# A change to a kernel

A Trainium2 kernel in Tile for eight cores. Each change is traced through the code before it is run; then its result is given, and at the end why.

## The inputs

From the reference program:

~~~python
kernel_name = 'mk_prb_d1_jaxref_r4_0bb327'
_drawn_inputs = setup_float32
def setup_float32(seed: int=0):
    np.random.seed(seed)
    _w = jnp.asarray
    def _L0_attn_setup():
        import jax, jax.numpy as jnp
        import numpy as np
        H = 16
        SEG = 512
        DIL = 8
        BLOCK_M = 64
        key = jax.random.key(0)
        k1, k2, k3 = jax.random.split(key, 3)
        B, M, D = (2, 2048, 256)
        x = jax.random.normal(k1, (B, M, D), dtype=jnp.float32)
        Wqkv = jax.random.normal(k2, (3 * D, D), dtype=jnp.float32) * 0.02
        Wout = jax.random.normal(k3, (D, D), dtype=jnp.float32) * 0.02
        return {'x': x, 'Wqkv': Wqkv, 'Wout': Wout}
    _L0_attn_in = _L0_attn_setup()
    def _L0_ffn_setup():
        import jax, jax.numpy as jnp
        import numpy as np
        HIDDEN = 256
        INTER = 1024
        key = jax.random.key(0)
        k1, k2, k3, k4, k5 = jax.random.split(key, 5)
        hidden_states = jax.random.normal(k1, (4, 512, HIDDEN), dtype=jnp.float32)
        W1 = jax.random.normal(k2, (HIDDEN, INTER), dtype=jnp.float32) * (1.0 / np.sqrt(HIDDEN))
        b1 = jax.random.normal(k3, (INTER,), dtype=jnp.float32) * 0.02
        W2 = jax.random.normal(k4, (INTER, HIDDEN), dtype=jnp.float32) * (1.0 / np.sqrt(INTER))
        b2 = jax.random.normal(k5, (HIDDEN,), dtype=jnp.float32) * 0.02
        return {'hidden_states': hidden_states, 'W1': W1, 'b1': b1, 'W2': W2, 'b2': b2}
    _L0_ffn_in = _L0_ffn_setup()
    _d = {'L0_attn_x': _L0_attn_in['x'], 'L0_attn_Wqkv': _L0_attn_in['Wqkv'], 'L0_attn_Wout': _L0_attn_in['Wout'], 'L0_ffn_W1': _L0_ffn_in['W1'], 'L0_ffn_b1': _L0_ffn_in['b1'], 'L0_ffn_W2': _L0_ffn_in['W2'], 'L0_ffn_b2': _L0_ffn_in['b2']}
    _x0 = _d['L0_attn_x']
    _d['L0_attn_x'] = jax.random.normal(jax.random.fold_in(jax.random.key(0), 1), (16, 1024, 256), dtype=_x0.dtype)
    del _x0
    return _d
def setup_float32(seed=0):
    import zlib
    import numpy as np
    out = dict(_drawn_inputs(seed))
    spreads = {}
    factors = {'L0_attn_Wqkv': 5.357, 'L0_attn_Wout': 5.332, 'L0_ffn_b1': 4.93, 'L0_ffn_b2': 3.541}
    for name, (base, spread) in spreads.items():
        noise = np.random.default_rng([zlib.crc32(name.encode()), seed]).standard_normal(out[name].shape)
        drawn = base * np.exp(spread * noise) if base else spread * noise
        out[name] = jnp.asarray(drawn.astype(out[name].dtype))
    for name, factor in factors.items():
        out[name] = (out[name] * factor).astype(out[name].dtype)
    return out
def setup_inputs():
    return {k: jnp.asarray(v).astype(jnp.bfloat16) for k, v in setup_float32(0).items()}
~~~

## The kernel

This version passes the check below.

~~~python
import numpy as np
import ml_dtypes
import concourse.bass as bass
import concourse.tile as tile
from concourse import mybir
from concourse.libnrt import ArmIdentity, get_dma_mask_from_physical
BF = mybir.dt.bfloat16
F32 = mybir.dt.float32
ACT = mybir.ActivationFunctionType
ALU = mybir.AluOpType
AX = mybir.AxisListType
NSEG = 4
NJ = 4
D = 256
INTER = 1024
PA = {ArmIdentity(k, n=128).logical: ArmIdentity(k, n=128).pa for k in range(128)}
ORDER = """
vbd:G warm:A bn_0_0:D bn_0_2:D rs_0_0:A wqt_0:P0 xn_0_0:D rs_0_2:A xn_0_1:D wqe_0:A xt_0_0:P1
xn_0_3:D xn_0_2:D bn_1_0:D xte_0_0:A xt_0_1:P2 wqt_1:P3 xte_0_1:A wqe_1:A qq_0_1:P0 b1t:P1
qq_0_0:P2 rs_1_0:G b1e:D qqe_0_1:A bn_2_0:D f1_0_7:P3 qqe_0_0:A kk_0:P1 f1_0_0:P0 kke_0:A
f1_0_2:P2 xn_1_3:G f1e_0_7:A sc_0_1_0:P0 xn_1_2:D sc_0_0_1:P1 f1e_0_0:A xn_1_0:D wot:P1
mx_0_1_0:D f1_0_6:P3 xn_1_1:G f1e_0_2:A f1_0_5:P0 f1e_0_6:A f1_0_1:P2 mx_0_0_1:D rs_2_0:G
f1e_0_5:A xt_1:P3 f1e_0_1:A vv_0:P0 sb_0_1_0:D xte_1:A xn_2_1:G f1_0_4:P2 sb_0_0_1:D vve_0:A
sc_0_0_0:P0 woe:A xn_2_3:G kk_1:P3 f1_0_3:P0 f1e_0_4:A kke_1:D sc_0_1_1:P1 mx_0_0_0:D f1e_0_3:A
xn_2_2:G qq_1_0:P1 ex_0_1_0:A f1_1_7:P3 mx_0_1_1:D f1_1_3:P2 xn_2_0:G f1e_1_7:A f1_1_2:P0
qqe_1_0:A sb_0_0_0:D f1_1_6:P3 f1e_1_2:A rd_3_0:G xt_2:P1 f1e_1_6:A rd_0_2:G bn_3_0:D f1_1_4:P0
xte_2:A kb_1:G f1_1_0:P3 rd_0_0:G sc_1_0_1:P0 f1e_1_3:A sb_0_1_1:D f1_2_0:P1 rd_2_2:G f1e_1_4:A
qq_1_1:P2 rd_0_3:G f1e_2_0:A f1_2_6:P0 mx_1_0_1:D rd_0_1:G f1e_1_0:A kk_2:P1 sc_1_0_0:P1
rs_3_0:G qqe_1_1:A f1_1_1:P3 f1e_2_6:D kke_2:A ex_0_1_1:A f1_2_4:P2 mx_1_0_0:D xk_1:G qq_2_0:P1
f1e_1_1:A f2_0_0_0:P0 xk_2:G sb_1_0_1:D qqe_2_0:A f1_2_2:P3 f1e_2_4:A rd_1_2:G f2_0_1_0:P
ex_0_0_0:A sb_1_0_0:D xn_3_0:G ad_0_1:P1 sc_1_1_1:P0 ln_0_1:A an_0_1:P2 mx_1_1_1:D xn_3_3:G
sc_1_1_0:P1 re_0_1:A vv_1:P1 f1e_2_2:A f2_0_0_1:P mx_1_1_0:D rd_1_1:G f2_0_1_1:P vve_1:A
ex_0_0_1:A rd_3_1:G f1_2_5:P3 nm_0_1:D qq_2_1:P1 kb_2:G f1e_2_5:A sb_1_1_0:D ad_0_0:P2 xn_3_1:G
qqe_2_1:A f2_0_2_0:P3 ln_0_0:A sb_1_1_1:D an_0_0:P1 xn_3_2:G re_0_0:A f1_1_5:P2 ex_1_0_0:A
nm_0_0:D sc_2_1_1:P1 sc_2_1_0:P0 rd_2_1:G f2_0_3_0:P mx_2_1_0:D f1e_1_5:A xt_3:P1 rd_3_2:G
ex_1_1_1:A op_0_0:P rd_1_3:G f1_2_3:P2 mx_2_1_1:D xte_3:A rd_3_3:G op_0_1:P op_0_2:P op_0_3:P
rd_1_0:G fi_0_0:D f2_0_2_1:P f1e_2_3:A rd_2_3:G sb_2_1_0:D kk_3:P1 ex_1_1_0:A f1_2_1:P0 rd_2_0:G
qq_3_1:P2 kke_3:A sb_2_1_1:D f2_0_3_1:P f1e_2_1:A kb_3:G f1_3_1:P1 ex_1_0_1:A xk_3:G fi_0_1:D
sc_2_0_0:P0 sc_2_0_1:P1 qqe_3_1:A ad_1_1:P0 mx_2_0_0:D ad_1_0:P3 ln_1_1:A f2_1_2_0:P2 f1e_3_1:A
f2_1_3_0:P mx_2_0_1:D ln_1_0:A f1_3_2:P0 re_1_1:A f2_1_0_0:P1 sb_2_0_0:D f1e_3_2:A qq_3_0:P3
f2_1_2_1:P sb_2_0_1:D qqe_3_0:A an_1_1:P0 re_1_0:A an_1_0:P3 ex_2_1_1:A sc_3_0_1:P0 nm_1_1:D
sc_3_1_1:P1 f2_1_1_0:P nm_1_0:D ex_2_1_0:A vv_3:P0 mx_3_1_1:D f2_1_3_1:P vve_3:A f2_1_1_1:P
ex_2_0_0:A mx_3_0_1:D vv_2:P3 op_1_0:P op_1_1:P ex_2_0_1:A op_1_3:P sb_3_1_1:D f1_2_7:P0 vve_2:A
op_1_2:P f2_1_0_1:P f1e_2_7:A fi_1_1:D ad_2_1:P3 an_2_1:P0 sb_3_0_1:D ln_2_1:A ad_2_0:P2
sc_3_1_0:P1 ln_2_0:A an_2_0:P3 fi_1_0:D re_2_0:A sc_3_0_0:P0 f2_2_2_0:P2 mx_3_1_0:D re_2_1:A
f2_2_3_0:P ex_3_0_1:A f2_2_2_1:P nm_2_1:D f2_2_3_1:P ex_3_1_1:A nm_2_0:D f1_3_6:P1 sb_3_1_0:D
op_2_2:P f1e_3_6:A op_2_3:P f1_3_0:P0 fi_2_1:D f2_2_0_0:P3 ex_3_1_0:A mx_3_0_0:D op_2_0:P
f2_2_0_1:P f1e_3_0:A f2_2_1_0:P sb_3_0_0:D f2_2_1_1:P op_2_1:P f1_3_4:P1 fi_2_0:D ex_3_0_0:A
ad_3_1:P2 f1e_3_4:D f1_3_3:P0 ln_3_1:A ad_3_0:P3 f1e_3_3:D an_3_1:P1 re_3_1:A f1_3_7:P2 ln_3_0:A
nm_3_1:D f1_3_5:P0 re_3_0:A f1e_3_7:D an_3_0:P3 f1e_3_5:A f2_3_1_0:P1 nm_3_0:D f2_3_1_1:P
op_3_1:P f2_3_2_0:P1 fi_3_1:D f2_3_2_1:P op_3_2:P f2_3_3_0:P2 fi_3_2:D f2_3_0_0:P0 f2_3_3_1:P
op_3_3:P f2_3_0_1:P fi_3_3:D op_3_0:P fi_3_0:D
"""
PE_SUB = []
WARM = 7
N_SPLIT, SPLIT = 1, 2
PO_POOLS = "spsp"
def input_shard_spec():
    return {"L0_attn_x": (("core_a", "core_b", "hbm"), None, None)}
def kernel(tc, ins, outs):
    nc = tc.nc
    x, Wqkv, Wout = ins["L0_attn_x"], ins["L0_attn_Wqkv"], ins["L0_attn_Wout"]
    W1, b1, W2, b2 = ins["L0_ffn_W1"], ins["L0_ffn_b1"], ins["L0_ffn_W2"], ins["L0_ffn_b2"]
    out = outs[0]
    xv = x.rearrange("b t d -> (b t) d").rearrange("(s j p) d -> s p j d", s=NSEG, j=NJ, p=128)
    ov = out.rearrange("b t d -> (b t) d").rearrange(
        "(r s j p) d -> s j p r d", r=8, s=NSEG, j=NJ, p=128)
    ident_d = nc.inline_tensor(np.eye(128, dtype=ml_dtypes.bfloat16), name="ident_c")
    p = np.arange(128)
    mask_np = np.stack([((p // 16) % 2 == 0), ((p // 16) % 2 == 1)], axis=1).astype(np.float32)
    mask_d = nc.inline_tensor(mask_np, name="mask_c")
    with (
        tc.sbuf_pool(name="const", bufs=1) as cp,
        tc.sbuf_pool(name="persist", bufs=1) as pp,
        tc.sbuf_pool(name="work", bufs=2) as wp,
        tc.psum_pool(name="ps_sc", bufs=1) as ps_sc,
        tc.psum_pool(name="ps_p", bufs=1) as ps_p,
    ):
        xs = [pp.tile([128, NJ, D], BF, name=f"x{s}") for s in range(NSEG)]
        ident = cp.tile([128, 128], BF, name="ident")
        mask = cp.tile([128, 2], F32, name="mask")
        wqkv_raw = cp.tile([128, 6, D], BF, name="wqkv_raw")
        wout_raw = cp.tile([128, 2, D], BF, name="wout_raw")
        w1 = cp.tile([128, 2, INTER], BF, name="w1")
        w2 = cp.tile([128, 8, D], BF, name="w2")
        b1r = cp.tile([8, 128], BF, name="b1r")
        b2b = cp.tile([128, D], BF, name="b2b")
        wqkv_v = Wqkv.rearrange("(c p) d -> p c d", p=128)
        nc.sync.dma_start(out=xs[0][:, 0:2], in_=xv[0][:, 0:2])
        nc.scalar.dma_start(out=xs[0][:, 2:4], in_=xv[0][:, 2:4])
        nc.sync.dma_start(out=wqkv_raw[:, 0:2], in_=wqkv_v[:, 0:2])
        nc.scalar.dma_start(out=ident[:], in_=ident_d[:, :])
        nc.sync.dma_start(out=wqkv_raw[:, 2:6], in_=wqkv_v[:, 2:6])
        nc.sync.dma_start(out=xs[1][:], in_=xv[1])
        nc.sync.dma_start(out=b1r[:], in_=b1.rearrange("(c p) -> c p", p=128))
        nc.sync.dma_start(out=mask[:], in_=mask_d[:, :])
        nc.sync.dma_start(out=w1[:], in_=W1.rearrange("(c p) i -> p c i", p=128))
        nc.sync.dma_start(out=xs[2][:], in_=xv[2])
        nc.sync.dma_start(out=xs[3][:], in_=xv[3])
        nc.sync.dma_start(out=wout_raw[:], in_=Wout.rearrange("(c p) d -> p c d", p=128))
        nc.sync.dma_start(out=w2[:], in_=W2.rearrange("(c p) d -> p c d", p=128))
        nc.sync.dma_start(out=b2b[:], in_=b2[:].partition_broadcast(128))
        vbd = pp.tile([128, NSEG, 8, 32], BF, name="vbd")
        wqkvT = cp.tile([128, 2, 3 * D], BF, name="wqkvT")
        woutT = cp.tile([128, 2, D], BF, name="woutT")
        b1T = cp.tile([128, 8], F32, name="b1T")
        rx = pp.tile([128, NSEG, 7, NJ, D], BF, name="rx")
        def per_seg(pool, shape, dt, name):
            return [pool.tile(shape, dt, name=f"{name}{s}") for s in range(NSEG)]
        sts = per_seg(pp, [128, NJ, 6], F32, "st")
        mvs = per_seg(pp, [128, NJ, 2], F32, "mv")
        lnvs = per_seg(pp, [128, NJ], F32, "lnv")
        rstds = per_seg(pp, [128, NJ], F32, "rstd")
        xns = per_seg(pp, [128, NJ, D], BF, "xn")
        xnTs = per_seg(pp, [128, 2, 512], BF, "xnT")
        qTs = per_seg(pp, [128, 2, 512], BF, "qT")
        kbds = per_seg(pp, [128, 2, 2, 64], BF, "kbd")
        xbs = per_seg(pp, [128, NJ, D], F32, "xb")
        hTs = per_seg(pp, [128, 8, 512], BF, "hT")
        atTs = qTs
        ofs = xns
        live = {}
        czs = [pp.tile([128, 4, 32], BF, name=f"cz{k}") for k in range(2)] if PE_SUB else []
        wz = xns[NSEG - 1][:].rearrange("p a b -> p (a b)")[:, 0:512]
        mhalf = cp.tile([128, NJ], F32, name="mhalf")
        eps_ln = cp.tile([128, 1], F32, name="eps_ln")
        eps_den = cp.tile([128, 1], F32, name="eps_den")
        onesbd = cp.tile([128, 32], BF, name="onesbd")
        ws = per_seg(pp, [128, 8, 512], BF, "w")
        sds = [pp.tile([128, 1024], BF, name=f"sd{k}") for k in range(4 if PE_SUB else 5)]
        sds.append(wqkv_raw[:].rearrange("p a b -> p (a b)")[:, 0:1024])
        free_sd = list(range(len(sds)))
        def wtile(s):
            return ws[s]
        E = mybir.EngineType
        by_letter = {"P": nc.tensor, "A": nc.scalar, "D": nc.vector, "G": nc.gpsimd}
        banks = [ps_p.tile([128, 512], F32, name=f"p{k}") for k in range(4)]
        scs = [ps_sc.tile([128, 2, 512], F32, name=f"sc{k}") for k in range(2)]
        slot = [0]
        def bank(shape, dt):
            t = banks[slot[0]][:] if dt is F32 else banks[slot[0]][:].bitcast(dt)
            t = t[:, 0:int(np.prod(shape[1:]))]
            return t if len(shape) == 2 else t.rearrange("p (a b) -> p a b", a=shape[1])
        def copy(eng, dst, src):
            (nc.scalar.copy if eng is nc.scalar else nc.vector.tensor_copy)(dst, src)
        def xk(s, dc):
            return xnTs[s][:, dc].rearrange("p (k e) -> p k e", e=8)[:, :, 0]
        def u_warm(eng):
            nc.scalar.preload_act_table_set("natural_log_exp_and_others")
        def u_vbd(eng):
            nc.gpsimd.memset(vbd[:], 0.0)
            nc.gpsimd.memset(onesbd[:], 0.0)
            nc.gpsimd.memset(onesbd[0:64, 0:16], 1.0)
            nc.gpsimd.memset(onesbd[64:128, 16:32], 1.0)
            if PE_SUB:
                for cz in czs:
                    nc.gpsimd.memset(cz[:], 0.0)
        def u_wqt(eng, part):
            e0, e1 = ((0, 2), (2, 6))[part]
            pt = live["wq", part] = bank([128, 2, (e1 - e0) * 128], BF)
            for dc in range(2):
                for ec in range(e0, e1):
                    nc.tensor.transpose(pt[:, dc, (ec - e0) * 128:(ec - e0 + 1) * 128],
                                        wqkv_raw[:, ec, dc * 128:(dc + 1) * 128], ident[:])
        def u_wqe(eng, part):
            e0, e1 = ((0, 2), (2, 6))[part]
            copy(eng, wqkvT[:, :, e0 * 128:e1 * 128], live["wq", part][:])
        def u_b1t(eng):
            live["b1"] = bank([128, 8], BF)
            nc.tensor.transpose(live["b1"][:], b1r[:], ident[0:8, 0:8])
        def u_b1e(eng):
            copy(eng, b1T[:], live["b1"][:])
        def u_wot(eng):
            pt = live["wo"] = bank([128, 2, D], BF)
            for dc in range(2):
                for ec in range(2):
                    nc.tensor.transpose(pt[:, dc, ec * 128:(ec + 1) * 128],
                                        wout_raw[:, ec, dc * 128:(dc + 1) * 128], ident[:])
        def u_woe(eng):
            copy(eng, woutT[:], live["wo"][:])
        def u_bn(eng, s, a):
            b = a + 2 if s == 0 else NJ
            for j in range(a, b):
                nc.vector.bn_stats(sts[s][:, j, :], xs[s][:, j, :])
            for j in range(a, b):
                nc.vector.bn_aggr(mvs[s][:, j, :], sts[s][:, j, :])
        def u_rs(eng, s, a):
            b = a + 2 if s == 0 else NJ
            if eng is nc.scalar:
                nc.scalar.activation(lnvs[s][:, a:b], mvs[s][:, a:b, 1], ACT.Ln, bias=eps_ln[:])
                nc.scalar.activation(rstds[s][:, a:b], lnvs[s][:, a:b], ACT.Exp, scale=-0.5)
            else:
                nc.gpsimd.tensor_scalar(lnvs[s][:, a:b], mvs[s][:, a:b, 1], 1e-5, None, ALU.add)
                nc.gpsimd.tensor_tensor(rstds[s][:, a:b], lnvs[s][:, a:b], mhalf[:, a:b], ALU.pow)
        def u_xn(eng, s, j):
            eng.tensor_scalar(xns[s][:, j, :], xs[s][:, j, :], mvs[s][:, j, 0:1],
                              rstds[s][:, j:j + 1], ALU.subtract, ALU.mult)
        def u_rd(eng, s, j):
            nc.gpsimd.tensor_tensor(xbs[s][:, j, :], xs[s][:, j, :], b2b[:], ALU.add)
        def u_xt(eng, s, h=None):
            j0, j1 = (0, NJ) if h is None else (2 * h, 2 * h + 2)
            pt = live["xt", s, h] = bank([128, 2, (j1 - j0) * 128], BF)
            for j in range(j0, j1):
                for dc in range(2):
                    nc.tensor.transpose(pt[:, dc, (j - j0) * 128:(j - j0 + 1) * 128],
                                        xns[s][:, j, dc * 128:(dc + 1) * 128], ident[:])
        def u_xte(eng, s, h=None):
            dst = xnTs[s][:] if h is None else xnTs[s][:, :, h * 256:(h + 1) * 256]
            copy(eng, dst, live["xt", s, h][:])
        def u_kk(eng, s):
            pk = live["kk", s] = bank([128, 2, 64], F32)
            for c in range(2):
                for dc in range(2):
                    nc.tensor.matmul(pk[:, c, :], wqkvT[:, dc, D + c * 128:D + (c + 1) * 128],
                                     xk(s, dc), start=(dc == 0), stop=(dc == 1))
        def u_kke(eng, s):
            pk = live["kk", s]
            if s > 0:
                kr = live["kr", s] = wp.tile([128, 2, 64], BF, name="kr")
                copy(eng, kr[:], pk[:])
                return
            for h2 in range(2):
                if eng is nc.scalar:
                    eng.activation(kbds[s][:, :, h2, :], pk[:], ACT.Copy, scale=mask[:, h2:h2 + 1])
                else:
                    eng.tensor_scalar(kbds[s][:, :, h2, :], pk[:], mask[:, h2:h2 + 1], None, ALU.mult)
        def u_kb(eng, s):
            nc.gpsimd.tensor_tensor(kbds[s][:], live["kr", s][:].unsqueeze(2).broadcast_to([128, 2, 2, 64]),
                                    mask[:].unsqueeze(1).unsqueeze(3).broadcast_to([128, 2, 2, 64]), ALU.mult)
        def u_qq(eng, s, c):
            pq = live["qq", s, c] = bank([128, 512], F32)
            for dc in range(2):
                nc.tensor.matmul(pq[:], wqkvT[:, dc, c * 128:(c + 1) * 128], xnTs[s][:, dc, :],
                                 start=(dc == 0), stop=(dc == 1))
        def u_qqe(eng, s, c):
            copy(eng, qTs[s][:, c, :], live["qq", s, c][:])
        def u_xk(eng, s):
            live["xk", s] = wp.tile([128, 2, 128], BF, name="xk")
            for h2 in range(2):
                eng.tensor_copy(live["xk", s][:, :, 64 * h2:64 * h2 + 64],
                                xnTs[s][:].rearrange("p c (k e) -> p c k e", e=8)[:, :, :, 0])
        def u_vv(eng, s):
            pv = live["vv", s] = bank([128, 8, 32], F32)
            for dc in range(2):
                if s > 0:
                    nc.tensor.matmul(pv[:].rearrange("p a b -> p (a b)"), live["xk", s][:, dc, :],
                                     wqkvT[:, dc, 2 * D:3 * D], start=(dc == 0), stop=(dc == 1))
                    continue
                for h2 in range(2):
                    nc.tensor.matmul(pv[64 * h2:64 * h2 + 64].rearrange("p a b -> p (a b)"), xk(s, dc),
                                     wqkvT[:, dc, 2 * D:3 * D], start=(dc == 0), stop=(dc == 1))
        def u_vve(eng, s):
            pv = live["vv", s]
            copy(eng, vbd[0:64, s, :, 0:16], pv[0:64, :, 0:16])
            copy(eng, vbd[64:128, s, :, 16:32], pv[64:128, :, 16:32])
        def blocks(sc):
            return sc[:].rearrange("p h (n m) -> p (h n) m", m=64)
        def u_sc(eng, s, c, h):
            sc = live["sc", s, c, h] = scs[slot[0]]
            for k in range(2):
                rows = slice(64 * h + 32 * k, 64 * h + 32 * k + 32)
                nc.tensor.matmul(sc[:, k, :], kbds[s][rows, c].rearrange("p a b -> p (a b)"),
                                 qTs[s][rows, c, :], start=True, stop=(s, c, h) not in PE_SUB)
        def u_mx(eng, s, c, h):
            if (s, c, h) in PE_SUB:
                cm = live["mx", s, c, h] = czs[PE_SUB.index((s, c, h)) % 2]
                dst = cm[:, 2 * h:2 * h + 2, 0:8]
                src = live["sc", s, c, h][:].rearrange("p h (n m) -> p h n m", m=64)
            else:
                cm = live["mx", s, c, h] = wp.tile([128, 16], F32, name="cm", bufs=4)
                dst, src = cm[:], blocks(live["sc", s, c, h])
            nc.vector.tensor_reduce(dst, src, AX.X, ALU.max)
        def u_ct(eng, s, c, h):
            pt = live["ct", s, c, h] = bank([128, 128], BF)
            nc.tensor.transpose(pt[:], live["mx", s, c, h][:].rearrange("p a b -> p (a b)"), ident[:])
        def u_cte(eng, s, c, h):
            cT = live["cT", s, c, h] = wp.tile([128, 128], BF, name="cT", bufs=2)
            rows = slice(64 * h, 64 * h + 64)
            copy(eng, cT[rows, :], live["ct", s, c, h][rows, :])
        def u_cs(eng, s, c, h):
            for k in range(2):
                rows = slice(64 * h + 32 * k, 64 * h + 32 * k + 32)
                nc.tensor.matmul(live["sc", s, c, h][:, k, :], live["cT", s, c, h][rows, :], ind[rows, :],
                                 start=False, stop=True)
        def u_sb(eng, s, c, h):
            live["sd", s, c, h] = free_sd.pop(0)
            sd = live["sb", s, c, h] = sds[live["sd", s, c, h]]
            nc.vector.tensor_tensor(sd[:, 0:1024].rearrange("p (n m) -> p n m", m=64), blocks(live["sc", s, c, h]),
                                    live["mx", s, c, h][:].unsqueeze(2).broadcast_to([128, 16, 64]),
                                    ALU.subtract)
        def u_ex(eng, s, c, h):
            g = c * 4 + 2 * h
            src = (live["sc", s, c, h][:].rearrange("p k m -> p (k m)") if (s, c, h) in PE_SUB
                   else live["sb", s, c, h][:, 0:1024])
            nc.scalar.activation(wtile(s)[:, g:g + 2, :].rearrange("p a b -> p (a b)"), src, ACT.Exp, scale=0.25)
            if (s, c, h) not in PE_SUB:
                free_sd.append(live["sd", s, c, h])
        def u_an(eng, s, c):
            pn = live["an", s, c] = bank([128, 512], F32)
            for k in range(4):
                nc.tensor.matmul(pn[32 * k:32 * k + 32, :], vbd[:, s, 4 * c + k, :], wtile(s)[:, 4 * c + k, :],
                                 start=True, stop=True)
        def u_ad(eng, s, c):
            pd = live["ad", s, c] = bank([128, 512], F32)
            for k in range(4):
                nc.tensor.matmul(pd[32 * k:32 * k + 32, :], onesbd[:], wtile(s)[:, 4 * c + k, :],
                                 start=True, stop=True)
        def u_ln(eng, s, c):
            rec = live["re", s, c] = wp.tile([128, 512], F32, name="rec", bufs=3)
            nc.scalar.activation(rec[:], live["ad", s, c][:], ACT.Ln, bias=eps_den[:])
        def u_re(eng, s, c):
            rec = live["re", s, c]
            nc.scalar.activation(rec[:], rec[:], ACT.Exp, scale=-1.0)
        def u_nm(eng, s, c):
            nc.vector.tensor_tensor(atTs[s][:, c, :], live["an", s, c][:], live["re", s, c][:], ALU.mult)
        def u_f1(eng, s, i):
            ph = live["f1", s, i] = bank([128, 512], F32)
            for dc in range(2):
                nc.tensor.matmul(ph[:], w1[:, dc, i * 128:(i + 1) * 128], xnTs[s][:, dc, :],
                                 start=(dc == 0), stop=(dc == 1))
        def u_f1e(eng, s, i):
            ph = live["f1", s, i]
            if eng is nc.scalar:
                eng.activation(hTs[s][:, i, :], ph[:], ACT.Relu, bias=b1T[:, i:i + 1])
            else:
                eng.tensor_scalar(hTs[s][:, i, :], ph[:], b1T[:, i:i + 1], 0.0, ALU.add, ALU.max)
        def alone(s, j):
            return s == NSEG - 1
        def po(s, j):
            if alone(s, j):
                return live["po", s, j]
            return live["po", s, j // 2][:, j % 2, :]
        def group(s, j, n_mm):
            key = ("grp", s, j if alone(s, j) else j // 2)
            units_left = live.get(key, 3 if alone(s, j) else 6)
            first = key not in live
            live[key] = units_left - 1
            return [(first and k == 0, units_left == 1 and k == n_mm - 1) for k in range(n_mm)]
        def u_f2(eng, s, j, half):
            if half == 0 and alone(s, j):
                live["po", s, j] = (scs[slot[0]][:, 0, 0:D] if PO_POOLS[j] == "s"
                                    else bank([128, D], F32)[:])
            elif half == 0 and j % 2 == 0:
                live["po", s, j // 2] = bank([128, 2, D], F32)
            for k, (start, stop) in enumerate(group(s, j, 4)):
                i = 4 * half + k
                nc.tensor.matmul(po(s, j), hTs[s][:, i, j * 128:(j + 1) * 128], w2[:, i, :],
                                 start=start, stop=stop)
        def u_op(eng, s, j):
            for dc, (start, stop) in enumerate(group(s, j, 2)):
                nc.tensor.matmul(po(s, j), atTs[s][:, dc, j * 128:(j + 1) * 128], woutT[:, dc, :],
                                 start=start, stop=stop)
        def u_fi(eng, s, j):
            if s == NSEG - 1:
                nc.vector.tensor_tensor(ofs[s][:, j, :], po(s, j), xbs[s][:, j, :], ALU.add)
            else:
                js = slice(j * 2, j * 2 + 2)
                nc.vector.tensor_tensor(ofs[s][:, js, :], live["po", s, j][:], xbs[s][:, js, :], ALU.add)
        units = {k[2:]: f for k, f in list(locals().items()) if k.startswith("u_")}
        done = []
        with tc.manual_schedule(engines={E.PE, E.Activation, E.DVE, E.Pool}):
            nc.vector.memset(wz, 0.0)
            nc.gpsimd.memset(mhalf[:], -0.5)
            nc.gpsimd.memset(eps_ln[:], 1e-5)
            nc.gpsimd.memset(eps_den[:], 1e-10)
            pz = scs[0]
            def keep_warm(n):
                for k in range(n):
                    nc.tensor.matmul(pz[:, k % 2, :], wz[:, 0:128], wz, start=True, stop=True)
            keep_warm(WARM)
            for unit in ORDER.split():
                name, letter = unit.split(":")
                letter, slot[0] = letter[0], int(letter[1:] or 0)
                kind, *idx = name.split("_")
                units[kind](by_letter[letter], *map(int, idx))
                if name == "xt_0_1":
                    keep_warm(1)
                if kind == "fi":
                    done.append(tuple(map(int, idx)))
        pieces = []
        for n, (s, j) in enumerate(done):
            j0, j1 = (j, j + 1) if s == NSEG - 1 else (2 * j, 2 * j + 2)
            cuts = SPLIT if n >= len(done) - N_SPLIT else 1
            for q in range(cuts):
                pieces.append((s, j0, j1, q * 128 // cuts, (q + 1) * 128 // cuts))
        with tc.collective(replica_groups=[list(range(8))], shared_outs=[rx[:]], sems=len(pieces)) as cc:
            for arm in tc.SwitchCoreId([mybir.EngineType.Pool, mybir.EngineType.SP], n=128):
                r = arm.logical % 8
                base = arm.logical - r
                me = PA[arm.logical]
                if r == 0:
                    total = 0
                    for q in range(1, 8):
                        total += bin(get_dma_mask_from_physical(PA[base + q].phys, me.phys)).count("1")
                    cc.wait_entry_barrier(synchronizes=[rx[:]])
                    for k, (s, a, b, p0, p1) in enumerate(pieces):
                        if p0 == 0:
                            for j in range(a, b):
                                nc.sync.dma_start(out=ov[s, j][:, 0], in_=ofs[s][:, j])
                        cc.wait_inc(cc.sems[k], total, acquire=[rx[p0:p1, s, :, a:b]])
                        for j in range(a, b):
                            nc.sync.dma_start(out=ov[s, j][p0:p1, 1:8], in_=rx[p0:p1, s, :, j])
                else:
                    dst = PA[base]
                    for k, (s, a, b, p0, p1) in enumerate(pieces):
                        cc.remote_dma(rx[p0:p1, s, r - 1, a:b], ofs[s][p0:p1, a:b], remote_sem=cc.sems[k],
                                      pid=dst.pnc, routing_id=dst.rid,
                                      dma_engine_mask=get_dma_mask_from_physical(me.phys, dst.phys))
~~~

## The check

Each version is built for the chip and then run in the instruction-level simulator with its race detector on. The run must end, and the outputs must be finite and agree with the reference within bounds. A version can fail by a data race, a semaphore race, a deadlock, NaN or inf, wrong values, a read of memory that it has not written, or a refusal by the build. The simulator fills memory that was never written with NaN and refuses most reads of bytes that still belong to an earlier tile. Tile gives a tile its slot at its first write; tiles of one tag take their slots in the order in which the code first writes them, while other ready work may be reordered; a deadlock over slots is found when the kernel is built.

## Change 1, to the kernel above

~~~diff
--- before.py
+++ after.py
@@ -15,41 +15,41 @@
 INTER = 1024
 PA = {ArmIdentity(k, n=128).logical: ArmIdentity(k, n=128).pa for k in range(128)}
 ORDER = """
-vbd:G warm:A bn_0_0:D bn_0_2:D rs_0_0:A wqt_0:P0 xn_0_0:D rs_0_2:A xn_0_1:D wqe_0:A xt_0_0:P1
-xn_0_3:D xn_0_2:D bn_1_0:D xte_0_0:A xt_0_1:P2 wqt_1:P3 xte_0_1:A wqe_1:A qq_0_1:P0 b1t:P1
-qq_0_0:P2 rs_1_0:G b1e:D qqe_0_1:A bn_2_0:D f1_0_7:P3 qqe_0_0:A kk_0:P1 f1_0_0:P0 kke_0:A
-f1_0_2:P2 xn_1_3:G f1e_0_7:A sc_0_1_0:P0 xn_1_2:D sc_0_0_1:P1 f1e_0_0:A xn_1_0:D wot:P1
-mx_0_1_0:D f1_0_6:P3 xn_1_1:G f1e_0_2:A f1_0_5:P0 f1e_0_6:A f1_0_1:P2 mx_0_0_1:D rs_2_0:G
-f1e_0_5:A xt_1:P3 f1e_0_1:A vv_0:P0 sb_0_1_0:D xte_1:A xn_2_1:G f1_0_4:P2 sb_0_0_1:D vve_0:A
-sc_0_0_0:P0 woe:A xn_2_3:G kk_1:P3 f1_0_3:P0 f1e_0_4:A kke_1:D sc_0_1_1:P1 mx_0_0_0:D f1e_0_3:A
-xn_2_2:G qq_1_0:P1 ex_0_1_0:A f1_1_7:P3 mx_0_1_1:D f1_1_3:P2 xn_2_0:G f1e_1_7:A f1_1_2:P0
-qqe_1_0:A sb_0_0_0:D f1_1_6:P3 f1e_1_2:A rd_3_0:G xt_2:P1 f1e_1_6:A rd_0_2:G bn_3_0:D f1_1_4:P0
-xte_2:A kb_1:G f1_1_0:P3 rd_0_0:G sc_1_0_1:P0 f1e_1_3:A sb_0_1_1:D f1_2_0:P1 rd_2_2:G f1e_1_4:A
-qq_1_1:P2 rd_0_3:G f1e_2_0:A f1_2_6:P0 mx_1_0_1:D rd_0_1:G f1e_1_0:A kk_2:P1 sc_1_0_0:P1
-rs_3_0:G qqe_1_1:A f1_1_1:P3 f1e_2_6:D kke_2:A ex_0_1_1:A f1_2_4:P2 mx_1_0_0:D xk_1:G qq_2_0:P1
-f1e_1_1:A f2_0_0_0:P0 xk_2:G sb_1_0_1:D qqe_2_0:A f1_2_2:P3 f1e_2_4:A rd_1_2:G f2_0_1_0:P
-ex_0_0_0:A sb_1_0_0:D xn_3_0:G ad_0_1:P1 sc_1_1_1:P0 ln_0_1:A an_0_1:P2 mx_1_1_1:D xn_3_3:G
-sc_1_1_0:P1 re_0_1:A vv_1:P1 f1e_2_2:A f2_0_0_1:P mx_1_1_0:D rd_1_1:G f2_0_1_1:P vve_1:A
-ex_0_0_1:A rd_3_1:G f1_2_5:P3 nm_0_1:D qq_2_1:P1 kb_2:G f1e_2_5:A sb_1_1_0:D ad_0_0:P2 xn_3_1:G
-qqe_2_1:A f2_0_2_0:P3 ln_0_0:A sb_1_1_1:D an_0_0:P1 xn_3_2:G re_0_0:A f1_1_5:P2 ex_1_0_0:A
-nm_0_0:D sc_2_1_1:P1 sc_2_1_0:P0 rd_2_1:G f2_0_3_0:P mx_2_1_0:D f1e_1_5:A xt_3:P1 rd_3_2:G
-ex_1_1_1:A op_0_0:P rd_1_3:G f1_2_3:P2 mx_2_1_1:D xte_3:A rd_3_3:G op_0_1:P op_0_2:P op_0_3:P
-rd_1_0:G fi_0_0:D f2_0_2_1:P f1e_2_3:A rd_2_3:G sb_2_1_0:D kk_3:P1 ex_1_1_0:A f1_2_1:P0 rd_2_0:G
-qq_3_1:P2 kke_3:A sb_2_1_1:D f2_0_3_1:P f1e_2_1:A kb_3:G f1_3_1:P1 ex_1_0_1:A xk_3:G fi_0_1:D
-sc_2_0_0:P0 sc_2_0_1:P1 qqe_3_1:A ad_1_1:P0 mx_2_0_0:D ad_1_0:P3 ln_1_1:A f2_1_2_0:P2 f1e_3_1:A
-f2_1_3_0:P mx_2_0_1:D ln_1_0:A f1_3_2:P0 re_1_1:A f2_1_0_0:P1 sb_2_0_0:D f1e_3_2:A qq_3_0:P3
-f2_1_2_1:P sb_2_0_1:D qqe_3_0:A an_1_1:P0 re_1_0:A an_1_0:P3 ex_2_1_1:A sc_3_0_1:P0 nm_1_1:D
-sc_3_1_1:P1 f2_1_1_0:P nm_1_0:D ex_2_1_0:A vv_3:P0 mx_3_1_1:D f2_1_3_1:P vve_3:A f2_1_1_1:P
-ex_2_0_0:A mx_3_0_1:D vv_2:P3 op_1_0:P op_1_1:P ex_2_0_1:A op_1_3:P sb_3_1_1:D f1_2_7:P0 vve_2:A
-op_1_2:P f2_1_0_1:P f1e_2_7:A fi_1_1:D ad_2_1:P3 an_2_1:P0 sb_3_0_1:D ln_2_1:A ad_2_0:P2
-sc_3_1_0:P1 ln_2_0:A an_2_0:P3 fi_1_0:D re_2_0:A sc_3_0_0:P0 f2_2_2_0:P2 mx_3_1_0:D re_2_1:A
-f2_2_3_0:P ex_3_0_1:A f2_2_2_1:P nm_2_1:D f2_2_3_1:P ex_3_1_1:A nm_2_0:D f1_3_6:P1 sb_3_1_0:D
-op_2_2:P f1e_3_6:A op_2_3:P f1_3_0:P0 fi_2_1:D f2_2_0_0:P3 ex_3_1_0:A mx_3_0_0:D op_2_0:P
-f2_2_0_1:P f1e_3_0:A f2_2_1_0:P sb_3_0_0:D f2_2_1_1:P op_2_1:P f1_3_4:P1 fi_2_0:D ex_3_0_0:A
-ad_3_1:P2 f1e_3_4:D f1_3_3:P0 ln_3_1:A ad_3_0:P3 f1e_3_3:D an_3_1:P1 re_3_1:A f1_3_7:P2 ln_3_0:A
-nm_3_1:D f1_3_5:P0 re_3_0:A f1e_3_7:D an_3_0:P3 f1e_3_5:A f2_3_1_0:P1 nm_3_0:D f2_3_1_1:P
-op_3_1:P f2_3_2_0:P1 fi_3_1:D f2_3_2_1:P op_3_2:P f2_3_3_0:P2 fi_3_2:D f2_3_0_0:P0 f2_3_3_1:P
-op_3_3:P f2_3_0_1:P fi_3_3:D op_3_0:P fi_3_0:D
+vbd:G warm:A bn_0_0:D bn_0_2:D rs_0_0:A wqt_0:P0 xn_0_1:D rs_0_2:A xn_0_0:D wqe_0:A xt_0_0:P1
+xn_0_3:D xn_0_2:D bn_1_0:D xte_0_0:A xt_0_1:P2 wqt_1:P3 xte_0_1:A b1t:P0 wqe_1:A qq_0_0:P1 b1e:D
+f1_0_0:P2 rs_1_0:G qqe_0_0:A bn_2_0:D kk_0:P0 f1_0_6:P3 f1e_0_0:A qq_0_1:P1 f1e_0_6:A xn_1_2:G
+f1_0_7:P2 qqe_0_1:A xn_1_0:D f1_0_3:P3 xn_1_1:D kke_0:A xn_1_3:D f1_0_5:P1 rs_2_0:G bn_3_0:D
+f1e_0_3:A xt_1:P0 f1e_0_7:A sc_0_1_0:P0 xte_1:A sc_0_0_1:P1 xn_2_3:G vv_0:P3 xn_2_0:D f1_0_2:P2
+mx_0_1_0:D vve_0:A f1_1_6:P0 f1e_0_5:A rd_3_2:G f1_1_5:P3 mx_0_0_1:D f1e_0_2:A xn_2_2:G
+qq_1_0:P1 f1e_1_5:A qq_1_1:P2 sb_0_1_0:D qqe_1_0:A xn_2_1:G f1_1_1:P3 f1e_1_6:A f1_1_2:P1
+qqe_1_1:A sb_0_0_1:D rd_2_1:G kk_1:P0 f1e_1_1:A sc_0_1_1:P0 rd_0_0:G xt_2:P2 f1e_1_2:A kke_1:D
+mx_0_1_1:D wot:P3 kb_1:G xte_2:A f1_1_4:P0 rd_1_1:G f1_0_1:P1 woe:A sb_0_1_1:D rd_2_3:G
+sc_0_0_0:P1 f1e_1_4:A qq_2_0:P2 rs_3_0:G f1e_0_1:A f1_2_1:P3 mx_0_0_0:D ex_0_1_1:A sc_1_0_1:P0
+xk_1:G f1_0_4:P0 mx_1_0_1:D f1e_2_1:A f1_2_2:P1 xn_3_3:G f1e_0_4:A f1_1_0:P3 sb_0_0_0:D
+qqe_2_0:A f1_2_5:P0 rd_0_1:G f1e_2_2:A f2_0_2_0:P2 sb_1_0_1:D rd_0_3:G f1e_2_5:A sc_1_0_0:P1
+rd_3_1:G ex_0_0_1:A f2_0_3_0:P mx_1_0_0:D rd_3_0:G kk_2:P1 f1_1_7:P0 ex_0_0_0:A rd_0_2:G
+f2_0_2_1:P kke_2:D sb_1_0_0:D xn_3_1:G f1e_1_0:A sc_1_1_0:P0 f1_1_3:P1 f1e_1_7:A ad_0_0:P3
+mx_1_1_0:D kb_2:G f1e_1_3:A sc_1_1_1:P1 xn_3_2:G ln_0_0:A qq_2_1:P0 mx_1_1_1:D ex_0_1_0:A
+f1_2_0:P1 f2_0_3_1:P rd_2_0:G qqe_2_1:A sb_1_1_0:D ad_0_1:P3 xn_3_0:G f1e_2_0:A f2_0_0_0:P0
+ln_0_1:A f2_0_1_0:P sb_1_1_1:D rd_1_3:G re_0_0:A an_0_0:P1 rd_1_0:G an_0_1:P3 re_0_1:A nm_0_0:D
+sc_2_1_1:P0 ex_1_1_1:A xk_2:G sc_2_1_0:P1 f2_0_0_1:P nm_0_1:D xt_3:P1 rd_1_2:G mx_2_1_0:D
+ex_1_1_0:A op_0_2:P rd_2_2:G op_0_0:P f1_2_3:P3 xte_3:A mx_2_1_1:D op_0_3:P op_0_1:P f1e_2_3:A
+f2_0_1_1:P xk_3:G fi_0_1:D qq_3_0:P1 ex_1_0_1:A rd_3_3:G sb_2_1_1:D f1_2_6:P3 qqe_3_0:A
+f1_3_0:P2 ex_1_0_0:A sb_2_1_0:D f2_1_2_0:P1 f2_1_2_1:P f1e_3_0:A fi_0_0:D sc_2_0_1:P0 f1e_2_6:A
+sc_2_0_0:P1 ad_1_0:P2 mx_2_0_1:D ad_1_1:P0 ln_1_0:A f2_1_3_0:P ln_1_1:A vv_1:P3 mx_2_0_0:D
+f1_2_7:P2 vve_1:A re_1_0:A kk_3:P0 f2_1_0_0:P3 sb_2_0_1:D kke_3:A f1e_2_7:A f2_1_1_0:P kb_3:G
+vv_2:P0 re_1_1:A f2_1_1_1:P sb_2_0_0:D vve_2:A ex_2_1_0:A an_1_1:P2 an_1_0:P0 nm_1_1:D
+sc_3_0_0:P0 sc_3_0_1:P1 ex_2_1_1:A f2_1_0_1:P nm_1_0:D qq_3_1:P2 mx_3_0_0:D ex_2_0_0:A f1_2_4:P0
+op_1_1:P qqe_3_1:A op_1_2:P mx_3_0_1:D op_1_0:P f1e_2_4:A op_1_3:P f2_1_3_1:P ex_2_0_1:A
+fi_1_0:D f1_3_2:P2 fi_1_1:D f2_2_2_0:P0 f1e_3_2:A sb_3_0_0:D an_2_0:P3 ad_2_0:P1 ad_2_1:P2
+ln_2_0:A f2_2_3_0:P sb_3_0_1:D f2_2_3_1:P re_2_0:A ln_2_1:A sc_3_1_0:P0 nm_2_0:D sc_3_1_1:P1
+an_2_1:P1 re_2_1:A mx_3_1_1:D f2_2_0_0:P2 ex_3_0_1:A f1_3_5:P3 f2_2_1_0:P nm_2_1:D ex_3_0_0:A
+f2_2_2_1:P sb_3_1_1:D op_2_2:P f1e_3_5:A op_2_3:P f2_2_0_1:P fi_2_1:D ex_3_1_1:A ad_3_0:P1
+mx_3_1_0:D vv_3:P3 f1_3_3:P0 ln_3_0:A f2_2_1_1:P vve_3:A sb_3_1_0:D re_3_0:A op_2_0:P op_2_1:P
+f1e_3_3:A f1_3_6:P1 fi_2_0:D f1_3_7:P3 ex_3_1_0:A f1e_3_6:D f1_3_1:P0 f1e_3_7:A ad_3_1:P2
+f1e_3_1:D an_3_0:P1 ln_3_1:A f1_3_4:P3 nm_3_0:D re_3_1:A an_3_1:P0 f1e_3_4:D f2_3_3_0:P2
+nm_3_1:D f2_3_3_1:P op_3_3:P f2_3_1_0:P1 fi_3_3:D op_3_1:P f2_3_1_1:P f2_3_2_0:P1 fi_3_1:D
+op_3_2:P f2_3_2_1:P f2_3_0_0:P0 fi_3_2:D f2_3_0_1:P op_3_0:P fi_3_0:D
 """
 PE_SUB = []
 WARM = 7
~~~

### Trace

1. The diff has one hunk, the `ORDER` string.
   - It permutes units and reassigns slot digits for `banks[0..3]` and `scs[0..1]`.
   - It moves some units between engines: `xn_1_0`, `xn_1_1`, `xn_1_3` and `xn_2_0` are on D, and so are `f1e_3_6` and `f1e_3_1`.
   - It changes the order in which the `wp` tags are first written: `cm` (bufs=4), `rec` (bufs=3), `kr` (2) and `xk` (2).
   - It changes the use of `free_sd` and the order of `done`, hence of `pieces` and the semaphores.
   - Shapes and function bodies are unaltered.

2. Question: are any bytes read before they are written at the start? `rs_0_0` follows `bn_0_0`. `xn_0_1` and `xn_0_0` follow `rs_0_0`, and `xt_0_0` follows both. `xn_0_3` and `xn_0_2` follow `rs_0_2`. `wqe_1` precedes `kk_0`, and `qq_0_0` needs only `wqe_0` plus both `xte_0_*`. `b1e` precedes `f1e_0_0`. Each read has its writer emitted earlier.

3. Question: does a unit overwrite a bank before the reader of its old contents is emitted? The first trips, by bank:
   - b0: wqt_0/wqe_0, b1t/b1e, kk_0/kke_0, xt_1/xte_1, f1_1_6/f1e_1_6, kk_1/kke_1, f1_1_4, f1_0_4, f1_2_5, f1_1_7, qq_2_1, then `f2_0_0_0`.
   - b1: xt_0_0/xte, qq_0_0, qq_0_1, f1_0_5, qq_1_0, f1_1_2, f1_0_1, f1_2_2, kk_2, f1_1_3, f1_2_0, an_0_0/nm_0_0, xt_3/xte_3, qq_3_0.
   - b2: xt_0_1, f1_0_0, f1_0_7, f1_0_2, qq_1_1, xt_2, qq_2_0/qqe_2_0, then `f2_0_2_0`.
   - b3: wqt_1, f1_0_6, f1_0_3, vv_0, f1_1_5, f1_1_1, wot, f1_2_1, f1_1_0, ad_0_0, ad_0_1/ln_0_1, an_0_1/nm_0_1.

   In every pair the evacuation is named before the next writer. The Trainium skill's PSUM page warns that two engines in one bank and quadrant collide. The shared `banks` tiles give tracked dependencies, and none of these pairs is reversed.

4. A middle trip. `fi_0_1` reads b2 before `f1_3_0:P2`, `f1e_3_0` before `ad_1_0:P2`, and `ln_1_0` before `f1_2_7:P2`. `fi_0_0` reads b0 before `ad_1_1:P0`, then kk_3/kke_3, vv_2/vve_2, an_1_0/nm_1_0, f1_2_4/f1e_2_4 and `f2_2_2_0`. On b3, f1e_2_6 precedes `vv_1:P3`, and vve_1 precedes `f2_1_0_0:P3`. On b1, `f2_1_2_0` holds the bank until `fi_1_1`, then `ad_2_0`. The last trip: ln_3_1 frees b2 before `f2_3_3_0:P2`, and nm_3_0 frees b1 before `f2_3_1_0:P1`. No stale reader appears.

5. The score pair `scs`. On slot 0: sc_0_1_0, 0_1_1, 1_0_1, 1_1_0, 2_1_1, 2_0_1, 3_0_0, 3_1_0, then `f2_3_0_0`. On slot 1: 0_0_1, 0_0_0, 1_0_0, 1_1_1, 2_1_0, 2_0_0, 3_0_1, 3_1_1, then `f2_3_2_0`. Each `sb` of the old tenant is emitted before the next `sc`; for example `sb_1_1_0` precedes `sc_2_1_1:P0`. This closes.

6. Accumulation groups. `group` counts six units per pair and starts only on the first. Pair (0,1): f2_0_2_0, 3_0, 2_1, 3_1, op_0_2, op_0_3, then fi_0_1. Pair (0,0): f2_0_0_0, 1_0, 0_1, op_0_0, op_0_1, f2_0_1_1, then fi_0_0. The stop now falls on an f2 unit, which `units_left == 1` handles. The even `j`, half 0, comes first in every pair, so `live["po", ...]` exists. One `first_mm` per bank with disjoint columns is the form that the Trainium skill's PSUM page allows. For s=3 each group has three units and all are named before the `fi`.

7. hT, w and residual inputs. f2_0_2_0 needs f1e_0_0..3; the last, `f1e_0_1`, is earlier. f2_0_2_1 needs f1e_0_4, also earlier. f2_2_3_1 needs f1e_2_4, earlier. f2_3_3_1 needs f1e_3_4, the unit just before `f2_3_3_0`. ad_0_0 follows ex_0_0_1 and ex_0_0_0; ad_0_1 follows ex_0_1_0. All sixteen `rd` units precede their `fi`. `nm` writes qTs through `atTs` only after the `sc` units reading that half.

8. `free_sd`, six entries. Pops 0, 1, 2; ex_0_1_1 returns 2; pops 3, 4 leave [5, 2]. Then 1 and 3 return, sb_1_0_0 takes 5 (inside `wqkv_raw`, last read by `wqt_1` long before), and 0 returns. sb_1_1_0 takes 2 and sb_1_1_1 takes 1. The list never empties; at segment 2 it is [3,0,1,2,4] before sb_2_1_1.

9. Tag slots. The fifth `cm` (mx_1_0_1) needs sb_0_1_0, already emitted; the ninth (mx_2_1_0) needs sb_1_0_1; the thirteenth (mx_3_0_0) needs sb_2_1_1. All are earlier. The fourth `rec` (ln_1_1) needs nm_0_0, earlier. `kr` of s=3 needs kb_1, earlier.

10. The tag `xk`, bufs=2, differs. The text gives `xk_1:G`, `xk_2:G`, `f2_0_1_1:P xk_3:G fi_0_1:D`, and only later `ln_1_1:A vv_1:P3`. The third tile's first write therefore stands ahead of the first tile's last reader. Does this lock? Slot assignment comes at the write, so xk_3 on Pool must wait for vv_1 on PE.

11. Following that wait: after xk_3, Pool holds rd_3_3 and kb_3. PE from xk_3 to vv_1 runs qq_3_0, f1_2_6, f1_3_0, f2_1_2_0/1, sc_2_0_1, sc_2_0_0, ad_1_0, ad_1_1, f2_1_3_0. Their inputs are xnT3, hT1, kbd2 (from kb_2, earlier on Pool) and w of s=1. DVE runs fi_0_1, sb_2_1_1, sb_2_1_0, fi_0_0, using rd_0_0..3, all earlier. ACT runs ex, qqe, f1e and ln. None needs rd_3_3, xk_3 or kb_3. The first users are sc_3_0_0 (kb_3) and vv_3, both after vv_1. So per-engine order has no cycle: vv_1 completes, xk_1 is released and xk_3 proceeds. A scheduler that walked all four engines as a single line would stall here; `manual_schedule(engines={...})` names engines and its body is not printed.

12. Tail. `pieces` follows `done`; both the sender and the receiver enumerate the same list, and `sems=len(pieces)` matches. The last entry is (3,0), still split in two. Per-semaphore totals are unchanged.

13. Weighing: banks, groups, sd buffers and operands all close. The riskiest new access is xk_3's first write, ahead of vv_1 in the text. It is closed by the absence of any use of Pool's later work before `vv_1:P3`, with a build-time slot deadlock as the remaining risk. The forecast is a pass.

Verdict before the run: it passes the check (chance of passing: 66 in 100).

### Result

The version passed the check.

## Why change 1 passed

A near version deadlocked:

~~~text
concourse.bass_interp.DeadlockException: Deadlock detected!
Tile xk_543 (needed by I-544, InstTensorCopy from kernel.py::240) is waiting for a slot of tag 'xk' (without tag= or offset=, a tile's tag is its name) of pool 'work' (bufs=2); all of that tag's slots are held by xk_484, xk_500.
If the tiles on a line above must be live at the same time, raise bufs= for their tag or give some of them another tag.
Core 0, ins I-545, InstTensorCopy from kernel.py::240 deadlocked waiting for instruction I-544, InstTensorCopy from kernel.py::240 to start in instruction I-545
[cut]
~~~

From that version to this one:

~~~diff
--- before.py
+++ after.py
@@ -17,38 +17,38 @@
 ORDER = """
 vbd:G warm:A bn_0_0:D bn_0_2:D rs_0_0:A wqt_0:P0 xn_0_1:D rs_0_2:A xn_0_0:D wqe_0:A xt_0_0:P1
-xn_0_3:D xn_0_2:D bn_1_0:D xte_0_0:A xt_0_1:P2 wqt_1:P3 xte_0_1:A b1t:P0 wqe_1:A qq_0_1:P1 b1e:D
-f1_0_7:P2 rs_1_0:G qqe_0_1:A bn_2_0:D kk_0:P0 vv_0:P3 kke_0:A f1_0_5:P1 vve_0:A f1_0_1:P0
-xn_1_2:G f1e_0_7:A xn_1_1:D sc_0_1_1:P0 f1e_0_1:A xn_1_0:D sc_0_1_0:P1 f1_0_2:P3 xn_1_3:D
-rs_2_0:G mx_0_1_1:D f1e_0_5:A xt_1:P2 f1e_0_2:A f1_0_3:P0 mx_0_1_0:D xte_1:A rd_2_2:G f1_0_0:P1
-xn_2_2:G f1_0_6:P3 f1e_0_0:A sb_0_1_1:D qq_0_0:P2 f1e_0_6:A f1_1_3:P1 xn_2_1:G f1e_0_3:A
-sb_0_1_0:D f1_1_7:P3 qqe_0_0:A f1_0_4:P0 xn_2_3:G f1e_1_7:A f1_1_1:P2 bn_3_0:D f1e_1_3:A kk_1:P3
-sc_0_0_1:P0 kke_1:A xn_2_0:G sc_0_0_0:P1 f1e_0_4:A f1_1_5:P1 f1e_1_1:A qq_1_0:P3 mx_0_0_1:D
-kb_1:G f1e_1_5:A xt_2:P0 rd_0_3:G qqe_1_0:A mx_0_0_0:D qq_1_1:P2 xte_2:A rs_3_0:G f1_1_4:P1
-f1_1_0:P3 qqe_1_1:D f1e_1_4:A qq_2_0:P0 sb_0_0_0:D rd_1_2:G f1e_1_0:A f1_2_3:P2 xn_3_3:G
-qqe_2_0:A kk_2:P1 f1_2_6:P3 sb_0_0_1:D ex_0_1_1:A f1_2_1:P0 xn_3_0:G f1e_2_3:A sc_1_0_1:P1
-kke_2:D sc_1_1_1:P0 f1e_2_6:D f1e_2_1:A f2_0_2_0:P1 xn_3_1:G mx_1_0_1:D ex_0_0_0:A f2_0_2_1:P
-qq_2_1:P2 xn_3_2:G mx_1_1_1:D ex_0_0_1:A f2_0_3_0:P f1_2_0:P3 ex_0_1_0:A rd_3_2:G sb_1_0_1:D
-xt_3:P0 rd_2_0:G f1e_2_0:A sb_1_1_1:D rd_0_2:G sc_1_0_0:P1 qqe_2_1:A ad_0_1:P3 xte_3:A xk_2:G
-ad_0_0:P2 mx_1_0_0:D sc_1_1_0:P0 rd_2_3:G ln_0_0:A qq_3_1:P0 xk_3:G ln_0_1:A mx_1_1_0:D
-f1_2_7:P2 qqe_3_1:A rd_1_3:G qq_3_0:P3 f1e_2_7:A rd_3_3:G sb_1_0_0:D f1_2_5:P0 qqe_3_0:A
-f1_3_2:P2 kb_2:G f1e_2_5:A f2_0_3_1:P sb_1_1_0:D rd_3_1:G re_0_0:A an_0_0:P3 rd_3_0:G f1e_3_2:A
-an_0_1:P0 nm_0_0:D sc_2_0_1:P1 xk_1:G re_0_1:A sc_2_0_0:P0 wot:P2 mx_2_0_1:D f2_0_0_0:P3
-rd_0_0:G woe:A f2_0_1_0:P ex_1_0_1:A rd_1_0:G nm_0_1:D vv_1:P2 rd_2_1:G f2_0_1_1:P mx_2_0_0:D
-vve_1:A f1_3_5:P0 ex_1_1_1:A rd_0_1:G op_0_0:P rd_1_1:G f2_0_0_1:P sb_2_0_1:D f1e_3_5:A op_0_1:P
-ex_1_1_0:A op_0_3:P f1_1_6:P2 fi_0_0:D f1_2_4:P0 ex_1_0_0:A sb_2_0_0:D op_0_2:P f1_1_2:P3
-f1e_1_6:A fi_0_1:D sc_2_1_1:P1 f1e_1_2:A sc_2_1_0:P0 ad_1_0:P2 mx_2_1_1:D ad_1_1:P1 f1e_2_4:A
-f1_3_4:P3 ln_1_1:A f2_1_0_0:P0 mx_2_1_0:D f1e_3_4:A kk_3:P1 f2_1_0_1:P kke_3:A ln_1_0:A
-f2_1_2_0:P3 sb_2_1_1:D kb_3:G f2_1_3_0:P re_1_0:A f2_1_2_1:P re_1_1:A sb_2_1_0:D ex_2_1_1:A
-an_1_0:P1 an_1_1:P2 nm_1_0:D sc_3_1_1:P1 sc_3_1_0:P0 ex_2_0_1:A f2_1_1_0:P nm_1_1:D vv_2:P1
-mx_3_1_0:D f2_1_1_1:P ex_2_0_0:A op_1_1:P f1_2_2:P2 ex_2_1_0:A mx_3_1_1:D op_1_0:P op_1_2:P
-f2_1_3_1:P f1e_2_2:A fi_1_0:D op_1_3:P vve_2:A ad_2_0:P2 sb_3_1_1:D ad_2_1:P1 f2_2_0_0:P0
-ln_2_1:A f2_2_1_0:P sb_3_1_0:D ln_2_0:A f2_2_1_1:P re_2_0:A an_2_0:P1 fi_1_1:D re_2_1:A
-an_2_1:P2 sc_3_0_0:P1 nm_2_0:D ex_3_1_0:A sc_3_0_1:P0 f1_3_1:P3 nm_2_1:D f2_2_0_1:P ex_3_1_1:A
-mx_3_0_1:D f2_2_2_0:P1 op_2_0:P f1e_3_1:A op_2_1:P mx_3_0_0:D ad_3_1:P2 f2_2_3_0:P ln_3_1:A
-fi_2_0:D f1_3_0:P3 re_3_1:A f1_3_6:P2 sb_3_0_1:D f1e_3_0:A op_2_3:P f2_2_2_1:P f1e_3_6:A
-sb_3_0_0:D op_2_2:P ex_3_0_1:A f2_2_3_1:P vv_3:P0 fi_2_1:D f1_3_3:P3 ex_3_0_0:A f1_3_7:P2
-vve_3:D f1e_3_3:A f1e_3_7:D ad_3_0:P1 an_3_1:P0 ln_3_0:A f2_3_1_0:P3 nm_3_1:D re_3_0:A an_3_0:P2
-f2_3_3_0:P1 nm_3_0:D f2_3_3_1:P op_3_3:P op_3_1:P fi_3_3:D f2_3_2_0:P0 f2_3_1_1:P f2_3_0_0:P1
-fi_3_1:D op_3_0:P op_3_2:P f2_3_0_1:P f2_3_2_1:P fi_3_0:D fi_3_2:D
+xn_0_3:D xn_0_2:D bn_1_0:D xte_0_0:A xt_0_1:P2 wqt_1:P3 xte_0_1:A b1t:P0 wqe_1:A qq_0_0:P1 b1e:D
+f1_0_0:P2 rs_1_0:G qqe_0_0:A bn_2_0:D kk_0:P0 f1_0_6:P3 f1e_0_0:A qq_0_1:P1 f1e_0_6:A xn_1_2:G
+f1_0_7:P2 qqe_0_1:A xn_1_0:D f1_0_3:P3 xn_1_1:D kke_0:A xn_1_3:D f1_0_5:P1 rs_2_0:G bn_3_0:D
+f1e_0_3:A xt_1:P0 f1e_0_7:A sc_0_1_0:P0 xte_1:A sc_0_0_1:P1 xn_2_3:G vv_0:P3 xn_2_0:D f1_0_2:P2
+mx_0_1_0:D vve_0:A f1_1_6:P0 f1e_0_5:A rd_3_2:G f1_1_5:P3 mx_0_0_1:D f1e_0_2:A xn_2_2:G
+qq_1_0:P1 f1e_1_5:A qq_1_1:P2 sb_0_1_0:D qqe_1_0:A xn_2_1:G f1_1_1:P3 f1e_1_6:A f1_1_2:P1
+qqe_1_1:A sb_0_0_1:D rd_2_1:G kk_1:P0 f1e_1_1:A sc_0_1_1:P0 rd_0_0:G xt_2:P2 f1e_1_2:A kke_1:D
+mx_0_1_1:D wot:P3 kb_1:G xte_2:A f1_1_4:P0 rd_1_1:G f1_0_1:P1 woe:A sb_0_1_1:D rd_2_3:G
+sc_0_0_0:P1 f1e_1_4:A qq_2_0:P2 rs_3_0:G f1e_0_1:A f1_2_1:P3 mx_0_0_0:D ex_0_1_1:A sc_1_0_1:P0
+xk_1:G f1_0_4:P0 mx_1_0_1:D f1e_2_1:A f1_2_2:P1 xn_3_3:G f1e_0_4:A f1_1_0:P3 sb_0_0_0:D
+qqe_2_0:A f1_2_5:P0 rd_0_1:G f1e_2_2:A f2_0_2_0:P2 sb_1_0_1:D rd_0_3:G f1e_2_5:A sc_1_0_0:P1
+rd_3_1:G ex_0_0_1:A f2_0_3_0:P mx_1_0_0:D rd_3_0:G kk_2:P1 f1_1_7:P0 ex_0_0_0:A rd_0_2:G
+f2_0_2_1:P kke_2:D sb_1_0_0:D xn_3_1:G f1e_1_0:A sc_1_1_0:P0 f1_1_3:P1 f1e_1_7:A ad_0_0:P3
+mx_1_1_0:D kb_2:G f1e_1_3:A sc_1_1_1:P1 xn_3_2:G ln_0_0:A qq_2_1:P0 mx_1_1_1:D ex_0_1_0:A
+f1_2_0:P1 f2_0_3_1:P rd_2_0:G qqe_2_1:A sb_1_1_0:D ad_0_1:P3 xn_3_0:G f1e_2_0:A f2_0_0_0:P0
+ln_0_1:A f2_0_1_0:P sb_1_1_1:D rd_1_3:G re_0_0:A an_0_0:P1 rd_1_0:G an_0_1:P3 re_0_1:A nm_0_0:D
+sc_2_1_1:P0 ex_1_1_1:A xk_2:G sc_2_1_0:P1 f2_0_0_1:P nm_0_1:D xt_3:P1 rd_1_2:G mx_2_1_0:D
+ex_1_1_0:A op_0_2:P rd_2_2:G op_0_0:P f1_2_3:P3 xte_3:A mx_2_1_1:D op_0_3:P op_0_1:P f1e_2_3:A
+f2_0_1_1:P xk_3:G fi_0_1:D qq_3_0:P1 ex_1_0_1:A rd_3_3:G sb_2_1_1:D f1_2_6:P3 qqe_3_0:A
+f1_3_0:P2 ex_1_0_0:A sb_2_1_0:D f2_1_2_0:P1 f2_1_2_1:P f1e_3_0:A fi_0_0:D sc_2_0_1:P0 f1e_2_6:A
+sc_2_0_0:P1 ad_1_0:P2 mx_2_0_1:D ad_1_1:P0 ln_1_0:A f2_1_3_0:P ln_1_1:A vv_1:P3 mx_2_0_0:D
+f1_2_7:P2 vve_1:A re_1_0:A kk_3:P0 f2_1_0_0:P3 sb_2_0_1:D kke_3:A f1e_2_7:A f2_1_1_0:P kb_3:G
+vv_2:P0 re_1_1:A f2_1_1_1:P sb_2_0_0:D vve_2:A ex_2_1_0:A an_1_1:P2 an_1_0:P0 nm_1_1:D
+sc_3_0_0:P0 sc_3_0_1:P1 ex_2_1_1:A f2_1_0_1:P nm_1_0:D qq_3_1:P2 mx_3_0_0:D ex_2_0_0:A f1_2_4:P0
+op_1_1:P qqe_3_1:A op_1_2:P mx_3_0_1:D op_1_0:P f1e_2_4:A op_1_3:P f2_1_3_1:P ex_2_0_1:A
+fi_1_0:D f1_3_2:P2 fi_1_1:D f2_2_2_0:P0 f1e_3_2:A sb_3_0_0:D an_2_0:P3 ad_2_0:P1 ad_2_1:P2
+ln_2_0:A f2_2_3_0:P sb_3_0_1:D f2_2_3_1:P re_2_0:A ln_2_1:A sc_3_1_0:P0 nm_2_0:D sc_3_1_1:P1
+an_2_1:P1 re_2_1:A mx_3_1_1:D f2_2_0_0:P2 ex_3_0_1:A f1_3_5:P3 f2_2_1_0:P nm_2_1:D ex_3_0_0:A
+f2_2_2_1:P sb_3_1_1:D op_2_2:P f1e_3_5:A op_2_3:P f2_2_0_1:P fi_2_1:D ex_3_1_1:A ad_3_0:P1
+mx_3_1_0:D vv_3:P3 f1_3_3:P0 ln_3_0:A f2_2_1_1:P vve_3:A sb_3_1_0:D re_3_0:A op_2_0:P op_2_1:P
+f1e_3_3:A f1_3_6:P1 fi_2_0:D f1_3_7:P3 ex_3_1_0:A f1e_3_6:D f1_3_1:P0 f1e_3_7:A ad_3_1:P2
+f1e_3_1:D an_3_0:P1 ln_3_1:A f1_3_4:P3 nm_3_0:D re_3_1:A an_3_1:P0 f1e_3_4:D f2_3_3_0:P2
+nm_3_1:D f2_3_3_1:P op_3_3:P f2_3_1_0:P1 fi_3_3:D op_3_1:P f2_3_1_1:P f2_3_2_0:P1 fi_3_1:D
+op_3_2:P f2_3_2_1:P f2_3_0_0:P0 fi_3_2:D f2_3_0_1:P op_3_0:P fi_3_0:D
 """
 PE_SUB = []
~~~

The deciding place is the tag `xk`: `wp.tile([128, 2, 128], BF, name="xk")` in a pool with `bufs=2`, so a third tile needs an earlier one released. From the code, its last reader is `u_vv` for the same segment, and PE's units are emitted in `ORDER`, an order that `manual_schedule`, which lists `E.PE`, is taken to keep.

In this version Pool writes `xk_1:G`, `xk_2:G`, `xk_3:G`, while PE reads in the same order, `vv_1:P3`, `vv_2:P0`, `vv_3:P3`. `xk_3` must wait for `vv_1`, which stands later in the text. `vv_1` needs `xk_1`, already written. No PE, DVE or Activation unit before `vv_1` needs what Pool does after `xk_3` (`rd_3_3`, `kb_3`), so the wait ends. In the kernel before the change, `vv_1:P1` preceded `xk_3:G`.

The near version writes `xk_2:G`, `xk_3:G`, then `xk_1:G`, but keeps PE order `vv_1:P2`, `vv_2:P1`, `vv_3:P0`. `xk_1` waits for a slot that `vv_2` or `vv_3` must free; both follow `vv_1` on PE, and `vv_1` reads `xk_1`. The message reports the slot half of this: `xk_543` waits while `xk_484, xk_500` hold both slots. It names no segments, but the tag has only three tiles, first written in the order of the code, so the waiting one is segment 1's and the holders are those of segments 2 and 3.

On a chip. No chip run of this version is shown, and a pass in the simulator leaves that open.

The trace in hindsight. The forecast was right. Steps 10 and 11 decided it: they found `xk_3` ahead of `vv_1` and followed PE, DVE and Activation to show that `vv_1` can run.

Step 1 is false in "moves some units between engines: `xn_1_0`": `xn_1_0:D` stands before the change as well; `xn_1_1`, `xn_1_3` and `xn_2_0` did move from G to D. Its changed order of first writes holds within `cm` and `rec` only: `kr` and `xk` are first written for segments 1, 2, 3 both before and after, and their places among the other units changed. Step 11's "Their inputs are xnT3, hT1, kbd2" leaves out xnT2, read by `f1_2_6`, and qT2, read by the two `sc_2_0` units; `xte_2`, `qqe_2_0` and `qqe_2_1` are earlier. Its list for DVE leaves out `mx_2_0_1`, which needs `sc_2_0_1` and the `cm` slot that `sb_1_1_0` frees, both earlier and neither dependent on Pool's later work. So its finding stands.

Step 11's remark on a scheduler walking one line rested on the unprinted body of `manual_schedule`. The pass settles that doubt and step 13's build-time deadlock.

To carry over. When a hand-written order is permuted, compare for each tag with fewer slots than tiles the order of first writes with the order of last reads on the consuming engine. A writer may stand ahead of the release it waits for only if nothing leading to that release depends on that writer or on later work in its queue.
